# A change to a kernel

A Trainium2 kernel in raw Bass. Each change is traced through the code before it is run; then its result is given, and at the end why.

## The inputs

From the reference program:

~~~python
kernel_name = 'mk_seq_preln_d2_jaxref_r8_2b5cf1'
~~~

The reference program's inputs, by name, type and shape:

~~~text
L0_attn_x: float32 [1, 2048, 128]
L0_attn_wq: float32 [128, 1024]
L0_attn_wk: float32 [128, 1024]
L0_attn_wv: float32 [128, 1024]
L0_attn_wo: float32 [1024, 128]
L0_attn_ws1: float32 [128, 32]
L0_attn_bs1: float32 [32]
L0_attn_ws2: float32 [32, 1]
L0_attn_bs2: float32 [1]
L0_ffn_q_proj_w: float32 [128, 128]
L0_ffn_router_w: float32 [48, 128]
L0_ffn_aux_keys: float32 [512, 128]
L0_ffn_aux_values: float32 [512, 128]
L0_ffn_reliability_mask: float32 [512]
L0_ffn_unc_w1: float32 [32, 128]
L0_ffn_unc_b1: float32 [32]
L0_ffn_unc_w2: float32 [1, 32]
L0_ffn_unc_b2: float32 [1]
L0_ffn_gate_w1: float32 []
L0_ffn_gate_bias: float32 []
L1_attn_Wq: float32 [128, 128]
L1_attn_bq: float32 [128]
L1_attn_Wk: float32 [128, 128]
L1_attn_bk: float32 [128]
L1_attn_Wv: float32 [128, 128]
L1_attn_bv: float32 [128]
L1_attn_Wo: float32 [128, 128]
L1_attn_bo: float32 [128]
L1_ffn_alpha: float32 []
L1_ffn_w_gate: float32 [128, 8]
L1_ffn_b_gate: float32 [8]
L1_ffn_W1m: float32 [128, 512]
L1_ffn_b1m: float32 [512]
L1_ffn_W2m: float32 [512, 128]
L1_ffn_b2m: float32 [128]
L1_ffn_W1e: float32 [8, 128, 512]
L1_ffn_b1e: float32 [8, 512]
L1_ffn_W2e: float32 [8, 512, 128]
L1_ffn_b2e: float32 [8, 128]
~~~

## The kernel

This version passes the check below. Parts that the changes do not touch are left out, as marked.

~~~python
from contextlib import ExitStack
import numpy as np
import concourse.bass as bass
from concourse import mybir
F32 = mybir.dt.float32
BF16 = mybir.dt.bfloat16
F32R = mybir.dt.float32r
U32 = mybir.dt.uint32
ACT = mybir.ActivationFunctionType
ALU = mybir.AluOpType
AX_X = mybir.AxisListType.X
P = 128
N = 2048
D = 128
NT = N // P
BANK = 512
NC = N // BANK
TPB = BANK // P
# ... lines 19 to 25 left out
H1, HD1 = 16, 8
PARTS = 2
QROWS = PARTS * PARTS * HD1
KROWS = QROWS + PARTS
HALFP = P // 2
# ... lines 31 to 36 left out
def ln_block(nc, m, tag, first=False):
    with ExitStack() as ctx:
# ... lines 39 to 50 left out
        def _(sp):
# ... lines 52 to 54 left out
        def _(dve):
# ... lines 56 to 60 left out
            def variances(half, steps):
                own = slice(half * HALF, (half + 1) * HALF)
# ... lines 63 to 67 left out
            def invert(half):
                own = slice(half * HALF, (half + 1) * HALF)
# ... lines 70 to 86 left out
        def _(pool):
# ... lines 88 to 92 left out
        def _(act):
            for half in range(2):
                own = slice(half * HALF, (half + 1) * HALF)
                act.wait_ge(variance_steps, (2 * HALF + 1, 4 * HALF + 2)[half])
                nc.scalar.activation(m.std[:, own], m.rstd[:, own], ACT.Sqrt).then_inc(std_ready, 1)
            for c in range(NC):
                act.wait_ge(turned, c + 1)
                nc.scalar.activation(m.xnT[:, c * BANK:(c + 1) * BANK], m.psum[:, c, :], ACT.Copy)
        @block.tensor
        def _(pe):
            def keep_clock():
                nc.tensor.matmul(m.psum[:, NC, 0:P], m.ident[:, :], m.ones[:, :], start=True, stop=True)
            for step in range(2, 3 * HALF, 2):
                pe.wait_ge(variance_steps, step)
                keep_clock()
            for _ in range(FILLERS):
                keep_clock()
            for c in range(NC):
                pe.wait_ge(xn_ready, (TPB - 1) * (c + 1))
                pe.wait_ge(xn_pool_ready, c + 1)
                for i in range(TPB):
                    t = TPB * c + i
                    mm = nc.tensor.transpose(m.psum[:, c, i * P:(i + 1) * P], m.xn[:, t * D:(t + 1) * D], m.ident[:, :])
                mm.then_inc(turned, 1)
def setup_block(nc, m, a):
    with ExitStack() as ctx:
# ... lines 119 to 122 left out
        def _(sp):
            for half in range(2):
                own = slice(half * NT // 2, (half + 1) * NT // 2)
# ... lines 126 to 134 left out
        def _(dve):
# ... lines 136 to 140 left out
        def _(pool):
            nc.gpsimd.memset(m.ident[:, :], 0.0).then_inc(zeroed, 1)
# ... lines 143 to 152 left out
            nc.gpsimd.affine_select(out=m.ident[:, :], in_=m.ident[:, :], compare_op=ALU.not_equal, fill=1.0,
# ... lines 154 to 156 left out
            for part in range(2):
                for g0 in (0, P // 2):
                    rows = slice(g0, g0 + P // 2)
                    pool.wait_ge(patterned, 2 + 2 * (2 * part + g0 // (P // 2)))
                    i, w = m.split_ident[rows, part, :], m.split_mask[rows, part, :]
                    nc.gpsimd.affine_select(out=i, in_=i, compare_op=ALU.not_equal, fill=1.0,
                                            base=part * P // 2, pattern=[[-1, P]], channel_multiplier=1).then_inc(patterned, 1)
                    nc.gpsimd.affine_select(out=w, in_=w, compare_op=ALU.is_ge, fill=MASKED,
                                            base=part * P // 2, pattern=[[-1, P]], channel_multiplier=1).then_inc(patterned, 1)
def attn0_block(nc, m, a, loads):
    SCALE = HD0 ** -0.5
    TW = 3 * P
    with ExitStack() as ctx:
        def sb(name, shape, dt=F32):
            return ctx.enter_context(nc.sbuf_tensor(name, shape, dt))
        def sem(name):
            return ctx.enter_context(nc.semaphore(name))
# ... lines 174 to 196 left out
        low_ready = sem("low_ready")
# ... lines 198 to 200 left out
        v_ready, v_saved = sem("v_ready"), sem("v_saved")
# ... lines 202 to 223 left out
        def _(sp):
# ... lines 225 to 234 left out
            for r in range(0, LAST):
                for b in range(2):
                    sp.wait_ge(v_ready, r * 2 * NC + (b + 1) * NC)
# ... lines 238 to 243 left out
        def _(pe):
            nc.tensor.matmul(m.psum[0:UH, HIDDEN_B, 0:1], m.ws1[:, :], m.xnT[:, 0:1], start=True, stop=True).then_inc(score_hidden, 1)
# ... lines 246 to 249 left out
            def project(b, c, what, bank):
                if what == "v":
                    for i in range(TPB):
                        t = TPB * c + i
                        mm = nc.tensor.matmul(m.psum[:, bank, i * P:(i + 1) * P], m.xnT[:, t * P:(t + 1) * P],
                                              w_cur[:, b, 2, :], start=True, stop=True)
                    mm.then_inc(v_ready, 1)
                elif what == "q":
                    nc.tensor.matmul(m.psum[:, bank, :], w_cur[:, b, 0, :], m.xnT[:, c * BANK:(c + 1) * BANK],
                                     start=True, stop=True).then_inc(q_ready, 1)
                else:
                    nc.tensor.matmul(m.psum[:, bank, :], w_cur[:, b, 1, :], m.xnT[:, c * BANK:(c + 1) * BANK],
                                     start=True, stop=True).then_inc(k_ready, 1)
            def step(r, i, more=True):
                if i < ROUND or more:
# ... lines 265 to 271 left out
                    half = [slice(j * HD0, (j + 1) * HD0) for j in range(2)]
# ... lines 273 to 276 left out
                    for part in range(2):
                        for j in range(2):
                            mm = nc.tensor.matmul(m.psum[:, bank + j, 0:P], m.split_ident[half[j], part, :],
                                                  m.split_mask[half[j], part, :], start=False, stop=(part == 1))
                    mm.then_inc(scores_ready, 1)
                if job(i, more) and job(i, more)[1:] == (0, "q"):
                    q = job(i, more)[0]
                    pe.wait_ge(w_loaded[q % 2], (r + q // 2) * 48 + 48)
                    pe.wait_ge(v_saved, r * 2 * NC + q * NC)
                    project_globals(q % 2, J_B)
                w = i - 2
                if 0 <= w < ROUND or (w >= ROUND and more):
# ... lines 289 to 291 left out
                    for j in range(3):
                        mm = nc.tensor.transpose(m.psum[:, T_B, j * P:(j + 1) * P], pr[:, w % 4, j * P:(j + 1) * P],
                                                 m.ident[:, :])
                    mm.then_inc(pt_ready, 1)
                w = i - 3
                if 0 <= w < ROUND or (w >= ROUND and more):
                    b, s = w // NT % 2, w % NT
                    if s == 0:
                        pe.wait_ge(v_saved, r * 2 * NC + (w // NT + 1) * NC)
# ... lines 301 to 319 left out
                if job(i, more):
# ... lines 321 to 323 left out
                    elif what == "q":
                        pe.wait_ge(v_saved, r * 2 * NC + q * NC + c)
# ... lines 326 to 331 left out
            for c in range(NC):
# ... lines 333 to 338 left out
                if c >= 1:
                    pe.wait_ge(v_saved, c)
# ... lines 341 to 356 left out
        def _(dve):
            dve.sem_inc(y_added, 1)
            nc.vector.tensor_scalar(ws2r[:, :], m.ones[0:UH, :], m.ws2[:, 0:1], None, ALU.mult).then_inc(ws2_spread, 1)
            nc.vector.tensor_copy(gtok[:, 0:G0], m.xnT[:, 0:G0]).then_inc(token_copied, 1)
            nc.vector.tensor_copy(gtok[:, G0:2 * G0], m.xnT[:, 0:G0]).then_inc(token_copied, 1)
            def choose_token():
# ... lines 363 to 365 left out
                nc.vector.tensor_scalar(gate_m[:, :], gate_s[:, :], F32_LOW, None, ALU.is_lt).then_inc(low_ready, 1)
                dve.wait_ge(low_ready, 1)
                dve.wait_ge(token_copied, 2)
                for j in range(2):
                    nc.vector.copy_predicated(gtok[:, j * G0:j * G0 + 1], gate_m[:, :], m.xnT[:, G0:G0 + 1])\
# ... lines 371 to 384 left out
            def save_values(r, q, c, bank):
                dve.wait_ge(v_ready, r * 2 * NC + q * NC + c + 1)
                src = m.psum[:, bank, :].rearrange("p (t k) -> p t k", t=TPB)
                for j in range(2):
                    h = slice(j * HD0, (j + 1) * HD0)
                    mm = nc.vector.tensor_copy(vz[:, q % 2, j, TPB * c:TPB * (c + 1), h], src[:, :, h])
                mm.then_inc(v_saved, 1)
            def step(r, i, more=True):
# ... lines 393 to 418 left out
                if i % TPB == TPB - 1 and i > LAG:
# ... lines 420 to 422 left out
                    xg = m.x[:, g % NC * BANK:(g % NC + 1) * BANK]
# ... lines 424 to 439 left out
        def _(act):
            act.wait_ge(score_hidden, 1)
            nc.scalar.activation(gate_h[:, :], m.psum[0:UH, HIDDEN_B, 0:1], ACT.Gelu, bias=m.bs1[:, 0:1]).then_inc(score_gelu, 1)
            def save_queries(r, q, c):
                act.wait_ge(q_ready, r * 2 * NC + q * NC + c + 1)
                nc.scalar.activation(qs[:, q % 2, c * BANK:(c + 1) * BANK], m.psum[:, J_B, :],
                                     ACT.Copy, scale=SCALE).then_inc(q_saved, 1)
            def step(r, i, more=True):
# ... lines 448 to 462 left out
                if 0 <= w < ROUND or (w >= ROUND and more):
                    act.wait_ge(o_ready, r * ROUND + w + 1)
                    nc.scalar.activation(oT[:, w % 4, :], m.psum[:, O_B, 0:P], ACT.Copy).then_inc(o_saved, 1)
# ... lines 466 to 475 left out
        def _(pool):
            for p in range(0, PAIRS):
                for w in range(NT):
                    pool.wait_ge(rtotal_ready, p * NT + w + 1)
                    for cols, r in ((slice(0, 2 * P), slice(0, 2)), (slice(2 * P, 2 * WL), slice(2, 4))):
                        prw = pr[:, w % 4, cols].rearrange("p (j c) -> p j c", j=2)
# ... lines 482 to 484 left out
def memory_block(nc, m, a):
    REPLACED = -3e38
    REL_ROW = P // 2
    with ExitStack() as ctx:
        def sb(name, shape, dt=F32):
            return ctx.enter_context(nc.sbuf_tensor(name, shape, dt))
        def sem(name):
            return ctx.enter_context(nc.semaphore(name))
# ... lines 493 to 496 left out
        h1T = sb("h1T", [P, BANK])
# ... lines 498 to 526 left out
        def _(pe):
            nc.tensor.transpose(m.psum[:, 5, 0:P], m.qpT[:, :], m.ident[:, :]).then_inc(product_ready, 1)
            for c in range(NC):
                mm = nc.tensor.matmul(m.psum[c * UH:(c + 1) * UH, 4, :], m.uw1T[:, :], m.xnT[:, c * BANK:(c + 1) * BANK],
# ... lines 531 to 536 left out
            for c in range(NC):
                nc.tensor.matmul(m.psum[0:RD, c, :], routed[:, :], m.xnT[:, c * BANK:(c + 1) * BANK],
# ... lines 539 to 541 left out
            for s in range(NT + 3):
# ... lines 543 to 560 left out
                if 0 <= t < NT:
# ... lines 562 to 564 left out
                    for i in range(NKEY // P):
                        mm = nc.tensor.transpose(m.psum[:, 2 + t % 2, i * P:(i + 1) * P], wt[:, t % 2, i * P:(i + 1) * P],
                                                 m.ident[:, :])
# ... lines 568 to 580 left out
        def _(sp):
# ... lines 582 to 584 left out
        def _(pool):
# ... lines 586 to 591 left out
            for i, g0 in enumerate((0, HALFP)):
                edge = slice(g0 + QROWS, g0 + HALFP)
# ... lines 594 to 603 left out
        def _(dve):
# ... lines 605 to 609 left out
            for c in range(NC):
                dve.wait_ge(rq_ready, c + 2)
                nc.vector.tensor_copy(rqT[0:RD, c * BANK:(c + 1) * BANK], m.psum[0:RD, c, :]).then_inc(rq_saved, 1)
# ... lines 613 to 650 left out
                if 0 <= t < NT:
                    if t == 0:
                        dve.wait_ge(gate_ready, 1)
                    dve.wait_ge(wsum_ready, t + 1)
                    nc.vector.tensor_scalar(coef[:, t:t + 1], coef[:, t:t + 1], gate[:, t:t + 1], None, ALU.mult).then_inc(coef_ready, 1)
                t = s - 4
                if 0 <= t < NT:
                    dve.wait_ge(coef_ready, t + 1)
                    dve.wait_ge(agg_ready, t + 1)
                    dve.wait_ge(x_added, 1)
                    xt = m.x[:, t * D:(t + 1) * D]
                    nc.vector.scalar_tensor_tensor(xt, m.psum[:, 6 + t % 2, 0:D], coef[:, t:t + 1], xt,
                                                   ALU.mult, ALU.add).then_inc(y_added, 1)
                if s == 1:
                    gates()
        @block.scalar
        def _(act):
            act.wait_ge(product_ready, 1)
            nc.scalar.activation(qp[:, :], m.psum[:, 5, 0:P], ACT.Copy).then_inc(product_saved, 1)
            act.wait_ge(product_ready, 2)
            nc.scalar.activation(routed[:, :], m.psum[:, 6, 0:RD], ACT.Copy).then_inc(product_saved, 1)
            act.wait_ge(h1_ready, 1)
            nc.scalar.activation(h1T[:, :], m.psum[:, 4, :], ACT.Gelu, bias=m.ub1[:, 0:1]).then_inc(h1_saved, 1)
            def save_scores(t):
                act.wait_ge(sc_ready, t + 1)
                if t >= 4:
                    act.wait_ge(replaced, t - 3)
                nc.scalar.activation(sc[:, t % 4, :], m.psum[:, t % 2, :], ACT.Copy).then_inc(sc_saved, 1)
            save_scores(0)
            save_scores(1)
            act.wait_ge(var_ready, NT)
            nc.scalar.activation(logvar[:, :], mv[:, :, 1], ACT.Ln, bias=m.ones[:, 0:1], accum_out=logvar_sum[:, :])\
                .then_inc(logvar_ready, 1)
            act.wait_ge(learned_ready, 1)
            nc.scalar.activation(learned[:, :].rearrange("p (c i) -> p c i", i=TPB),
                                 m.psum[:, 5, 0:NT].rearrange("p (i c) -> p c i", c=NC), ACT.Sigmoid, bias=m.ub2[:, 0:1]).then_inc(sigmoid_ready, 1)
            for s in range(NT + 1):
                if s < NT:
                    act.wait_ge(nbest_ready, s + 1)
                    if s >= 2:
                        act.wait_ge(wt_ready, s - 1)
                    nc.scalar.activation(ex[:, s % 2, :], sc[:, s % 4, :], ACT.Exp, bias=nbest[:, s:s + 1]).then_inc(ex_ready, 1)
                if s == 1:
                    act.wait_ge(gate_step, 5)
                    nc.scalar.activation(gate[:, :], gate[:, :], ACT.Sigmoid, scale=m.gw[:, 0:1], bias=m.gb[:, 0:1])\
                        .then_inc(gate_ready, 1)
                t = s - 1
                if 0 <= t < NT:
                    act.wait_ge(wT_ready, t + 1)
                    if t >= 2:
                        act.wait_ge(agg_ready, t - 1)
                    nc.scalar.activation(wT[:, t % 2, :], m.psum[:, 2 + t % 2, :], ACT.Copy).then_inc(wT_saved, 1)
                if s + 2 < NT:
                    save_scores(s + 2)
def load_first(m, sp, u):
    i, c = 1 - u // NC, u % NC
    cols = slice(c * BANK, (c + 1) * BANK)
    sp.wait_ge(m.stored[u % 2], 16 * (u // 2 + 1))
    for j in range(PARTS):
        part = slice(HALFP + j * PARTS * HD1, HALFP + (j + 1) * PARTS * HD1)
        if i:
            sp.dma_start(m.kf[part, 0, cols].bitcast(F32), m.k_parts[:, 0:HD1, cols]).then_inc(m.first_k, 16)
        else:
            q = m.q_parts[j, 0:HD1, cols].rearrange("(o d) n -> o d n", o=1).broadcast_to([PARTS, HD1, BANK])
            sp.dma_start(m.qf[part, 0, cols].bitcast(F32), q).then_inc(m.first_q[c], 16)
def project1_block(nc, m, a):
    with ExitStack() as ctx:
        def sb(name, shape, dt=F32):
            return ctx.enter_context(nc.sbuf_tensor(name, shape, dt))
        def sem(name):
            return ctx.enter_context(nc.semaphore(name))
        wsw = sb("wsw", [P, 2, P])
        direct = sb("direct", [P, 2, BANK])
        partner = sb("partner", [P, 2, BANK])
        rot = sb("rot", [P, 3, BANK])
        parts = m.parts
        swapped = sem("swapped")
        qk_ready, partner_ready = sem("qk_ready"), sem("partner_ready")
        rot_ready, high_ready, low_ready = sem("rot_ready"), sem("high_ready"), sem("part_low_ready")
        v_ready, v_saved = sem("v1_ready"), sem("v1_saved")
# ... lines 731 to 736 stand in the diff
            for u in range(JOBS):
                i, c = 1 - u // NC, u % NC
                if u >= 3:
                    pe.wait_ge(partner_ready, u - 2)
                rhs = m.xnT[:, c * BANK:(c + 1) * BANK]
                nc.tensor.matmul(m.psum[:, 2 * (u % 3), :], weights[i][:, :], rhs, start=True, stop=True)
                nc.tensor.matmul(m.psum[:, 2 * (u % 3) + 1, :], wsw[:, i, :], rhs, start=True, stop=True).then_inc(qk_ready, 1)
            for c in range(NC):
                if c >= 2:
                    pe.wait_ge(v_saved, c - 1)
                for i in range(TPB):
                    t = c * TPB + i
# ... lines 749 to 754 stand in the diff
                src = weights[i][:, :].rearrange("p (f two) -> p f two", two=2)
                dst = wsw[:, i, :].rearrange("p (f two) -> p f two", two=2)
                for k in range(2):
                    nc.vector.tensor_copy(dst[:, :, k], src[:, :, 1 - k]).then_inc(swapped, 1)
            for u in range(JOBS):
                i, c = 1 - u // NC, u % NC
                dve.wait_ge(qk_ready, u + 1)
                if u >= 2:
                    dve.wait_ge(rot_ready, u - 1)
                cols = slice(c * BANK, (c + 1) * BANK)
                nc.vector.scalar_tensor_tensor(direct[:, u % 2, :], m.psum[:, 2 * (u % 3), :], biases[i][:, 0:1],
                                               m.cos[:, cols], ALU.add, ALU.mult)
                nc.vector.scalar_tensor_tensor(partner[:, u % 2, :], m.psum[:, 2 * (u % 3) + 1, :], biases_sw[i][:, 0:1],
                                               m.sin[:, cols], ALU.add, ALU.mult).then_inc(partner_ready, 1)
                dve.wait_ge(partner_ready, u + 1)
                if u >= 3:
                    dve.wait_ge(low_ready, u - 2)
                nc.vector.tensor_tensor(rot[:, u % 3, :], direct[:, u % 2, :], partner[:, u % 2, :], ALU.add).then_inc(rot_ready, 1)
        @block.scalar
        def _(act):
            for u in range(JOBS):
# ... lines 776 to 785 stand in the diff
                i, c = 1 - u // NC, u % NC
                pool.wait_ge(high_ready, u + 1)
                cols = slice(c * BANK, (c + 1) * BANK)
                nc.gpsimd.tensor_tensor(parts[:, i, 1, cols], rot[:, u % 3, :], parts[:, i, 0, cols].bitcast(F32),
                                        ALU.subtract).then_inc(low_ready, 1)
        @block.sync
        def _(sp):
            for u in range(JOBS):
                i, c = 1 - u // NC, u % NC
                cols = slice(c * BANK, (c + 1) * BANK)
                sp.wait_ge(low_ready, u + 1)
                sp.dma_start((m.q_parts, m.k_parts)[i].rearrange("s r n -> r s n")[:, :, cols],
                             parts[:, i, :, cols].bitcast(F32)).then_inc(m.stored[u % 2], 16)
                if u >= 1:
                    load_first(m, sp, u - 1)
def attn1_block(nc, m, a, loads):
    SCALE = HD1 ** -0.5
    with ExitStack() as ctx:
        def sb(name, shape, dt=F32):
            return ctx.enter_context(nc.sbuf_tensor(name, shape, dt))
        def sem(name):
            return ctx.enter_context(nc.semaphore(name))
        SLOTS = 2
        VB = 3
        qf, kf = m.qf, m.kf
        vx = sb("vx", [P, VB, NT, VCOLS])
        pb = sb("pb", [P, 3, NC, BANK])
        rowmax = sb("rowmax", [P, 2, NT, 2])
        nfull = sb("nfull", [P, NT])
        nparts = sb("nparts", [P, PARTS * NT], F32R)
        nT = sb("nT", [PARTS * NT, P], F32R)
        acc = sb("acc", [P, BANK])
        rlast = sb("rlast", [P, NT])
        rows_loaded = [sem(f"rows_loaded{b}") for b in range(SLOTS)]
        scores_loaded = [sem(f"scores_loaded{b}") for b in range(SLOTS)]
        vx_zeroed, vx_ready = sem("vx_zeroed"), sem("vx_ready")
        rows_ready, rows_reduced = sem("rows_ready"), sem("rows_reduced")
        nmax_ready, nhigh_ready, nparts_ready = sem("nmax_ready"), sem("nhigh_ready"), sem("nparts_ready")
        nT_ready, nT_saved, max_rows_loaded = sem("nT_ready"), sem("nT_saved"), sem("max_rows_loaded")
        st_ready, exp_ready, av_done = sem("st_ready"), sem("exp1_ready"), sem("av_done")
        acc_saved, att_moved = sem("acc_saved"), sem("att_moved")
        x_biased, inverted, divided = sem("x_biased"), sem("inverted"), sem("divided")
        o_ready, x_added = sem("o1_ready"), sem("o1_added")
        last_ready, rlast_ready, x_final = sem("last_ready"), sem("rlast_ready"), sem("x_final")
        stats_ready, moments_ready, var_ready = sem("stats3_ready"), sem("moments3_ready"), sem("var3_ready")
        std_ready, rstd_ready = sem("std3_ready"), sem("rstd3_ready")
        xn_ready, xn_pool_ready, turned = sem("xn3_ready"), sem("xn3_pool_ready"), sem("turned3")
        main_loaded = sem("main_loaded")
        block = ctx.enter_context(nc.Block())
        M_B, A_B = 0, 6
        MAXIMA = (0, 1, 2, 3)
        TURNING = (4, 5, 7)
        UNITS = NT * NC
        HALVES = 2 * NT
        HALF_B = BANK // 2
        LEAD = 12
        STEPS = H1 * NT
        LOAD = 16 * 2 * PARTS
        UNITS_OF_CHUNK = TPB * NC
# ... lines 845 to 850 stand in the diff
        mv = m.moments[:, :].rearrange("p (t c) -> p t c", c=2)
        halves = m.psum[:, :, :].rearrange("p b (i c) -> p (b i) c", i=2)
        FIRST_HALF = (0, 8, 12, 4)
        def last_out(t):
            return halves[:, FIRST_HALF[t // TPB] + t % TPB, :]
        SCORES, ROWS = slice(0, HALFP), slice(HALFP, P)
        def slot(h):
            return h % SLOTS
        bank_of, freed_by = {}, {}
        last_reader = {bank: None for bank in TURNING}
        def take(use, ring, reader, count):
            bank = ring[len(bank_of) % len(ring)]
            bank_of[use], freed_by[use] = bank, last_reader.get(bank, (rows_reduced, H1 * HALVES))
            last_reader[bank] = (reader, count)
        take(("max", 0), TURNING, nT_saved, 1)
        for s in range(STEPS):
            for c in range(NC):
                take((s, c), TURNING if s < STEPS - NT else TURNING + MAXIMA[0:2], exp_ready, s * NC + c + 1)
                if s % NT == NT - 2 and c == 1 and s // NT + 1 < H1:
                    take(("max", s // NT + 1), TURNING, nT_saved, s // NT + 2)
        @block.sync
        def _(sp):
            def load(h, half, loaded):
                b = slot(h)
                hd = slice(h * HD1, (h + 1) * HD1)
                for j in range(PARTS):
                    part = slice(half.start + j * PARTS * HD1, half.start + (j + 1) * PARTS * HD1)
                    q = m.q_parts[j, hd, :].rearrange("(o d) n -> o d n", o=1).broadcast_to([PARTS, HD1, N])
                    sp.dma_start(qf[part, b, :].bitcast(F32), q).then_inc(loaded[b], 16)
                    sp.dma_start(kf[part, b, :].bitcast(F32), m.k_parts[:, hd, :]).then_inc(loaded[b], 16)
            def load_rows(h):
                if h >= SLOTS:
                    sp.wait_ge(rows_reduced, (h - SLOTS + 1) * HALVES)
                load(h, ROWS, rows_loaded)
            def load_scores(h):
                if h >= SLOTS:
                    sp.wait_ge(av_done, (h - SLOTS + 1) * NT)
                load(h, SCORES, scores_loaded)
            def max_rows(h):
                b = slot(h)
                sp.wait_ge(nT_saved, h + 1)
                for j in range(PARTS):
                    sp.dma_start(qf[QROWS + j:QROWS + j + 1, b, :].bitcast(F32),
                                 nT[j * NT:(j + 1) * NT, :].bitcast(F32)).then_inc(max_rows_loaded, 16)
            def move_sums(h):
                sp.wait_ge(acc_saved, h + 1)
                for c in range(NC):
                    for dst, r in ((m.sumsT, c * VCOLS), (m.attT, c * VCOLS + HD1)):
                        sp.dma_start(dst[h * HD1:(h + 1) * HD1, c * BANK:(c + 1) * BANK], acc[r:r + HD1, :]).then_inc(att_moved, 16)
            sp.wait_ge(m.stored[0], 16 * NC)
            load_first(m, sp, 2 * NC - 1)
            load_rows(1)
            load_scores(0)
            max_rows(0)
            load_rows(2)
            load_scores(1)
            for h in range(H1 - 1):
                max_rows(h + 1)
                if h + 3 < H1:
                    load_rows(h + 3)
                if h + 2 < H1:
                    load_scores(h + 2)
                move_sums(h)
                if h == 0:
                    for dst, src in loads:
                        sp.dma_start(dst, src, allow_slow_non_contiguous=True).then_inc(main_loaded, 16)
            sp.wait_ge(att_moved, (H1 - 1) * MOVES)
            sp.wait_ge(main_loaded, 16 * len(loads))
        @block.tensor
        def _(pe):
            def rows(g, n):
                t, c, u = n // NC, n % NC, n // 2
                b = slot(g)
                if n == 0 and g == 0:
                    pe.wait_ge(m.first_k, 16 * PARTS * NC)
                if g == 0 and n % UNITS_OF_CHUNK == 0:
                    pe.wait_ge(m.first_q[n // UNITS_OF_CHUNK], 16 * PARTS)
                if n == 0 and g:
                    pe.wait_ge(rows_loaded[b], (g // SLOTS + b) * LOAD)
                if n % 2 == 0 and g * HALVES + u >= 2:
                    pe.wait_ge(rows_reduced, g * HALVES + u - 1)
                mm = nc.tensor.matmul(m.psum[:, M_B + (u % 2) * 2 + n % 2, :], qf[ROWS, b, t * P:(t + 1) * P],
                                      kf[ROWS, b, c * BANK:(c + 1) * BANK], start=True, stop=True)
                if n % 2:
                    mm.then_inc(rows_ready, 1)
            def free_bank(use):
                if freed_by[use]:
                    reader, count = freed_by[use]
                    pe.wait_ge(reader, count)
                return bank_of[use]
            def turn_max(g):
                bank = free_bank(("max", g))
                pe.wait_ge(nparts_ready, g + 1)
                nc.tensor.transpose(m.psum[0:PARTS * NT, bank, 0:P], nparts[:, :].bitcast(F32), m.ident[:, :]).then_inc(nT_ready, 1)
            def weigh(h, t, part):
                if part == 0:
                    pe.wait_ge(exp_ready, h * UNITS + (t + 1) * NC)
                    if t == 0:
# ... lines 949 to 960 stand in the diff
                b = slot(h)
                if t == 0:
                    pe.wait_ge(scores_loaded[b], (h // SLOTS + 1) * LOAD)
                    pe.wait_ge(max_rows_loaded, (h + 1) * 32)
                def scores(c):
                    bank = free_bank((s, c))
                    nc.tensor.matmul(m.psum[:, bank, :], kf[SCORES, b, t * P:(t + 1) * P],
                                     qf[SCORES, b, c * BANK:(c + 1) * BANK], start=True, stop=True).then_inc(st_ready, 1)
                for c in range(NC):
                    n = UNITS + LEAD + s * NC + c
                    if c != 1:
                        scores(c)
                    if n < H1 * UNITS:
                        rows(n // UNITS, n % UNITS)
                    if c == 1:
                        scores(c)
                        if s >= 2:
                            weigh((s - 2) // NT, (s - 2) % NT, 0)
                        if t == NT - 2 and h + 1 < H1:
                            turn_max(h + 1)
                    if c == NC - 1 and s >= 2:
                        weigh((s - 2) // NT, (s - 2) % NT, 1)
            def project_heads(c):
                if c == 0:
                    pe.wait_ge(rows_reduced, H1 * HALVES)
                pe.wait_ge(divided, c + 1)
                if c >= 2:
                    pe.wait_ge(x_added, c - 1)
                for i in range(TPB):
                    t = c * TPB + i
                    mm = nc.tensor.matmul(m.psum[:, OUT_B[c % 2], i * P:(i + 1) * P], m.attT[0:MOVED, t * P:(t + 1) * P],
                                          m.woT[0:MOVED, :], start=True, stop=True)
                mm.then_inc(o_ready, 1)
            def project_last(c):
                if c == 0:
                    pe.wait_ge(acc_saved, H1)
                if FIRST_HALF[c] // 2 in OUT_B:
                    pe.wait_ge(x_added, NC)
                rows_of = slice(c * VCOLS, (c + 1) * VCOLS)
                for i in range(TPB):
                    mm = nc.tensor.matmul(last_out(c * TPB + i)[:, 0:D + 1], acc[rows_of, i * P:(i + 1) * P],
                                          m.wo_last[rows_of, :], start=True, stop=True)
                mm.then_inc(last_ready, 1)
            def turn():
                pe.wait_ge(x_final, HALF)
                for step in range(2, 2 * HALF, 2):
                    pe.wait_ge(stats_ready, step)
                    nc.tensor.matmul(m.psum[:, 0, 0:P], m.ident[:, :], m.ones[:, :], start=True, stop=True)
                for _ in range(FILLERS):
                    nc.tensor.matmul(m.psum[:, 0, 0:P], m.ident[:, :], m.ones[:, :], start=True, stop=True)
                for c in range(NC):
                    pe.wait_ge(xn_ready, (TPB - 1) * (c + 1))
                    pe.wait_ge(xn_pool_ready, c + 1)
                    bank = FIRST_HALF[c] // 2
                    for i in range(TPB):
                        t = TPB * c + i
                        mm = nc.tensor.transpose(m.psum[:, bank, i * P:(i + 1) * P], m.xn[:, t * D:(t + 1) * D], m.ident[:, :])
# ... lines 1018 to 1031 stand in the diff
            weigh(H1 - 1, NT - 2, 1)
            project_heads(0)
            weigh(H1 - 1, NT - 1, 0)
            weigh(H1 - 1, NT - 1, 1)
            project_heads(1)
            project_heads(2)
            project_last(0)
            project_heads(3)
            for c in range(1, NC):
                project_last(c)
            turn()
        @block.vector
        def _(dve):
            def reduce_rows(v):
                g, u = v // HALVES, v % HALVES
                dve.wait_ge(rows_ready, v + 1)
                nc.vector.tensor_reduce(rowmax[:, g % 2, u // 2, u % 2:u % 2 + 1],
                                        m.psum[:, M_B + (u % 2) * 2:M_B + (u % 2) * 2 + 2, :].rearrange("p b c -> p (b c)"),
                                        AX_X, ALU.max).then_inc(rows_reduced, 1)
            def save_maxima(g):
                dve.wait_ge(rows_reduced, (g + 1) * HALVES)
                if g >= 1:
                    dve.wait_ge(nparts_ready, g)
                nc.vector.tensor_reduce(nfull[:, :], rowmax[:, g % 2, :, :], AX_X, ALU.max, negate=True).then_inc(nmax_ready, 1)
            for v in range(H1 * HALVES):
                reduce_rows(v)
                if v % HALVES == HALVES - 1:
                    save_maxima(v // HALVES)
            def divide(c):
                cols = slice(c * BANK, (c + 1) * BANK)
                nc.vector.reciprocal(m.sumsT[0:MOVED, cols], m.sumsT[0:MOVED, cols]).then_inc(inverted, 1)
                dve.wait_ge(inverted, c + 1)
                nc.vector.tensor_tensor(m.attT[0:MOVED, cols], m.attT[0:MOVED, cols], m.sumsT[0:MOVED, cols],
                                        ALU.mult).then_inc(divided, 1)
            def add(c):
                dve.wait_ge(o_ready, c + 1)
                xc = m.x[:, c * BANK:(c + 1) * BANK]
                nc.vector.tensor_tensor(xc, xc, m.psum[:, OUT_B[c % 2], :], ALU.add).then_inc(x_added, 1)
            def add_last_head(c):
                dve.wait_ge(last_ready, c + 1)
                dve.wait_ge(x_added, c + 1)
                own = slice(c * TPB, (c + 1) * TPB)
                nc.vector.reciprocal(rlast[:, own], halves[:, FIRST_HALF[c]:FIRST_HALF[c] + TPB, D]).then_inc(rlast_ready, 1)
                dve.wait_ge(rlast_ready, c + 1)
                for t in range(c * TPB, (c + 1) * TPB):
                    xt = m.x[:, t * D:(t + 1) * D]
                    nc.vector.scalar_tensor_tensor(xt, last_out(t)[:, 0:D], rlast[:, t:t + 1], xt, ALU.mult, ALU.add).then_inc(x_final, 1)
            def stats(half):
                dve.wait_ge(x_final, (half + 1) * HALF)
                for t in range(half * HALF, (half + 1) * HALF):
                    nc.vector.bn_stats(m.stats[:, t * 6:t * 6 + 6], m.x[:, t * D:(t + 1) * D]).then_inc(stats_ready, 1)
            def variances(half):
                own = slice(half * HALF, (half + 1) * HALF)
                dve.wait_ge(stats_ready, (half + 1) * HALF)
                for t in range(half * HALF, (half + 1) * HALF):
                    nc.vector.bn_aggr(m.moments[:, t * 2:t * 2 + 2], m.stats[:, t * 6:t * 6 + 6]).then_inc(moments_ready, 1)
                dve.wait_ge(moments_ready, (half + 1) * HALF)
                nc.vector.tensor_scalar(m.rstd[:, own], mv[:, own, 1], EPS, None, ALU.add).then_inc(var_ready, 1)
            def invert(half):
                own = slice(half * HALF, (half + 1) * HALF)
                dve.wait_ge(std_ready, half + 1)
                nc.vector.reciprocal(m.rstd[:, own], m.std[:, own]).then_inc(rstd_ready, 1)
            def normalise(half):
                dve.wait_ge(rstd_ready, half + 1)
                for t in range(half * HALF, (half + 1) * HALF):
                    if t % TPB != POOL_TILE:
                        nc.vector.tensor_scalar(m.xn[:, t * D:(t + 1) * D], m.x[:, t * D:(t + 1) * D],
                                                mv[:, t, 0:1], m.rstd[:, t:t + 1], ALU.subtract, ALU.mult).then_inc(xn_ready, 1)
            dve.wait_ge(att_moved, (H1 - 1) * MOVES)
            for c in range(NC):
                divide(c)
            dve.wait_ge(x_biased, 1)
            for c in range(NC - 1):
                add(c)
            add_last_head(0)
            add(NC - 1)
            add_last_head(1)
            stats(0)
            variances(0)
            add_last_head(2)
# ... lines 1112 to 1119 left out
        def _(act):
            def save_turned(g):
# ... lines 1122 to 1124 left out
                nc.scalar.activation(nT[:, :], m.psum[0:PARTS * NT, bank_of[("max", g)], 0:P], ACT.Copy).then_inc(nT_saved, 1)
            def save_sums(h):
# ... lines 1127 to 1129 left out
                nc.scalar.activation(acc[:, :], m.psum[:, A_B, :], ACT.Copy).then_inc(acc_saved, 1)
            save_turned(0)
            for s in range(STEPS):
                h, t = s // NT, s % NT
                for c in range(NC):
# ... lines 1135 to 1141 left out
                    if c == 1 and t == NT - 2 and h + 1 < H1:
                        save_turned(h + 1)
            save_sums(H1 - 1)
            for half in range(2):
                own = slice(half * HALF, (half + 1) * HALF)
                act.wait_ge(var_ready, half + 1)
                nc.scalar.activation(m.std[:, own], m.rstd[:, own], ACT.Sqrt).then_inc(std_ready, 1)
            for c in range(NC):
                act.wait_ge(turned, c + 1)
                nc.scalar.activation(m.xnT[:, c * BANK:(c + 1) * BANK], m.psum[:, FIRST_HALF[c] // 2, :], ACT.Copy,
                                     accum_out=m.xnT_sum[:, c:c + 1])
        @block.gpsimd
        def _(pool):
# ... lines 1155 to 1158 left out
            for h in range(H1):
# ... lines 1160 to 1162 left out
                nc.gpsimd.tensor_tensor(vx[:, h % VB, :, HD1:2 * HD1], m.v1[:, :, h * HD1:(h + 1) * HD1], bv, ALU.add).then_inc(vx_ready, 1)
                for g in (range(VB) if h == VB - 1 else (h,) if h >= VB else ()):
# ... lines 1165 to 1169 left out
                    nc.gpsimd.tensor_tensor(nparts[:, NT:PARTS * NT], nfull[:, :], nparts[:, 0:NT].bitcast(F32),
                                            ALU.subtract).then_inc(nparts_ready, 1)
                if h == H1 // 2:
# ... lines 1173 to 1182 left out
def experts_block(nc, m, a, out):
    K = NETS * HT
    with ExitStack() as ctx:
        def sb(name, shape, dt=F32):
            return ctx.enter_context(nc.sbuf_tensor(name, shape, dt))
        def sem(name):
            return ctx.enter_context(nc.semaphore(name))
# ... lines 1190 to 1192 left out
        hT = sb("hT", [P, 2, K, BANK])
# ... lines 1194 to 1215 left out
        HALF_B = BANK // 2
        @block.sync
        def _(sp):
# ... lines 1219 to 1236 left out
        def _(dve):
# ... lines 1238 to 1263 left out
            for c in range(2):
                dve.wait_ge(y_ready, c + 1)
                xc = m.x[:, c * BANK:(c + 1) * BANK]
# ... lines 1267 to 1272 left out
            for c in range(NC - 1):
                dve.wait_ge(y_ready, 2 + c + 1)
                xc = m.x[:, c * BANK:(c + 1) * BANK]
                nc.vector.tensor_tensor(xc, xc, m.psum[:, PARTS_Y[c], :], ALU.add).then_inc(y_added, 1)
            for half, bank in enumerate(LAST_Y):
                dve.wait_ge(y_ready, 2 + NC + half)
                cols = slice(half * HALF_B, (half + 1) * HALF_B)
                xh = m.x[:, (NC - 1) * BANK + half * HALF_B:(NC - 1) * BANK + (half + 1) * HALF_B]
                nc.vector.tensor_tensor(xh, xh, m.psum[:, bank, cols], ALU.add).then_inc(y_added, 1)
        @block.gpsimd
        def _(pool):
# ... lines 1284 to 1289 left out
        def _(act):
# ... lines 1291 to 1300 left out
        def _(pe):
# ... lines 1302 to 1304 left out
            def hidden(c, i):
                for k in range(HT):
# ... lines 1307 to 1309 left out
                    nc.tensor.matmul(m.psum[:, n % RING, :], w1[:, i, k * P:(k + 1) * P], m.xnT[:, c * BANK:(c + 1) * BANK],
# ... lines 1311 to 1348 left out
def build(nc, a, out):
    with ExitStack() as ctx:
        def sb(name, shape, dt=F32):
            return ctx.enter_context(nc.sbuf_tensor(name, shape, dt))
# ... lines 1353 to 1355 left out
        m.xnT = sb("xnT", [P, N])
# ... lines 1357 to 1360 left out
        m.ident = sb("ident", [P, P])
# ... lines 1362 to 1372 left out
        m.psum = ctx.enter_context(nc.psum_tensor("psum", [P, 8, BANK], F32))
# ... lines 1374 to 1392 left out
        cos_t = nc.inline_tensor(np.tile(np.cos(angle), (H1, 1)).astype(np.float32), "cos_table").ap()
        sin_t = nc.inline_tensor(np.tile(np.sin(angle) * sign, (H1, 1)).astype(np.float32), "sin_table").ap()
# ... lines 1395 to 1402 left out
        for c in range(NC):
            rows = slice(c * UH, (c + 1) * UH)
# ... lines 1405 to 1410 left out
        for c in range(NC):
            loads.append((m.wo_last[c * VCOLS + HD1:c * VCOLS + 2 * HD1, 0:D], a["L1_attn_Wo"][(H1 - 1) * HD1:H1 * HD1, :]))
        with ExitStack() as layer:
            def lb(name, shape, dt=F32):
                return layer.enter_context(nc.sbuf_tensor(name, shape, dt))
# ... lines 1416 to 1424 left out
        with ExitStack() as layer:
            def lb(name, shape, dt=F32):
                return layer.enter_context(nc.sbuf_tensor(name, shape, dt))
            m.qf, m.kf = lb("qf", [P, 2, N], F32R), lb("kf", [P, 2, N], F32R)
            m.fill = lb("fill", [P, BANK], F32R)
            m.parts = lb("parts", [P, 2, PARTS, N], F32R)
            m.stored = [layer.enter_context(nc.semaphore(f"parts_stored{i}")) for i in range(2)]
            m.first_k = layer.enter_context(nc.semaphore("first_k"))
            m.first_q = [layer.enter_context(nc.semaphore(f"first_q{c}")) for c in range(NC)]
            memory_block(nc, m, a)
            m.q_parts = nc.dram_tensor("q_parts", [PARTS, P, N], F32, kind="Internal").ap()
            m.k_parts = nc.dram_tensor("k_parts", [PARTS, P, N], F32, kind="Internal").ap()
            m.v1, m.attT, m.sumsT = lb("v1", [P, NT, D]), lb("attT", [P, N]), lb("sumsT", [P, N])
# ... lines 1438 to 1468 left out
~~~

## The check

Each version is built for the chip and then run in the instruction-level simulator with its race detector on. The run must end, and the outputs must be finite and agree with the reference within bounds. A version can fail by a data race, a semaphore race, a deadlock, NaN or inf, wrong values, a read of memory that it has not written, or a refusal by the build. The simulator fills memory that was never written with NaN and refuses most reads of bytes that still belong to an earlier tile.

## Change 1, to the kernel above

~~~diff
--- before.py
+++ after.py
@@ -731,6 +731,7 @@
         block = ctx.enter_context(nc.Block())
         weights, biases, biases_sw = (m.wqT, m.wkT), (m.bq, m.bk), (m.bqs, m.bks)
         JOBS = 2 * NC
+        FILL = 3
         @block.tensor
         def _(pe):
             pe.wait_ge(swapped, 4)
@@ -749,6 +750,10 @@
                     mm = nc.tensor.matmul(m.psum[:, 6 + c % 2, i * P:(i + 1) * P], m.xnT[:, t * P:(t + 1) * P], m.wvT[:, :],
                                           start=True, stop=True)
                 mm.then_inc(v_ready, 1)
+            for u in (JOBS - 2, JOBS - 1):
+                pe.wait_ge(low_ready, u + 1)
+                for _ in range(FILL):
+                    nc.tensor.matmul(m.psum[:, 4, :], m.ident[:, :], m.xnT[:, 0:BANK], start=True, stop=True)
         @block.vector
         def _(dve):
             for i in range(2):
@@ -776,10 +781,10 @@
                 i, c = 1 - u // NC, u % NC
                 act.wait_ge(rot_ready, u + 1)
                 nc.scalar.activation(parts[:, i, 0, c * BANK:(c + 1) * BANK], rot[:, u % 3, :], ACT.Copy).then_inc(high_ready, 1)
-            for c in range(NC):
-                act.wait_ge(v_ready, c + 1)
-                nc.scalar.activation(m.v1[:, c * TPB:(c + 1) * TPB, :].rearrange("p t d -> p (t d)"), m.psum[:, 6 + c % 2, :],
-                                     ACT.Copy).then_inc(v_saved, 1)
+                for c in {JOBS - 2: (0,), JOBS - 1: (1, 2, 3)}.get(u, ()):
+                    act.wait_ge(v_ready, c + 1)
+                    nc.scalar.activation(m.v1[:, c * TPB:(c + 1) * TPB, :].rearrange("p t d -> p (t d)"), m.psum[:, 6 + c % 2, :],
+                                         ACT.Copy).then_inc(v_saved, 1)
         @block.gpsimd
         def _(pool):
             for u in range(JOBS):
@@ -845,6 +850,7 @@
         MOVES = 16 * 2 * NC
         MOVED = (H1 - 1) * HD1
         OUT_B = (2, 3)
+        WARM, FILL = 8, 2
         HALF = NT // 2
         POOL_TILE = TPB - 1
         FILLERS = 6
@@ -949,12 +955,15 @@
                         if h >= 1:
                             pe.wait_ge(acc_saved, h)
                         pe.wait_ge(vx_ready, h + 1)
-                cols = slice(part * HALF_B, (part + 1) * HALF_B)
+                whole = h == H1 - 1
+                if whole and part == 1:
+                    return
+                cols = slice(0, BANK) if whole else slice(part * HALF_B, (part + 1) * HALF_B)
                 for c in range(NC):
                     mm = nc.tensor.matmul(m.psum[c * VCOLS:(c + 1) * VCOLS, A_B, cols], vx[:, h % VB, t, :],
                                           pb[:, (h * NT + t) % 3, c, cols], start=(t == 0 and part == 0),
-                                          stop=(t == NT - 1 and part == 1))
-                if part == 1:
+                                          stop=(t == NT - 1 and (part == 1 or whole)))
+                if part == 1 or whole:
                     mm.then_inc(av_done, 1)
             def step(s):
                 h, t = s // NT, s % NT
@@ -1018,14 +1027,21 @@
                     mm.then_inc(turned, 1)
             def keep_clock():
                 nc.tensor.matmul(m.psum[:, A_B, :], m.fill[SCORES, 0:P], m.fill[SCORES, :], start=True, stop=True)
+            for _ in range(WARM):
+                keep_clock()
+            pe.wait_ge(m.first_k, 16 * PARTS * NC)
+            for _ in range(WARM):
+                keep_clock()
             for n in range(UNITS):
                 rows(0, n)
-                keep_clock()
+                for _ in range(FILL):
+                    keep_clock()
             for n in range(LEAD):
                 if n == 8:
                     turn_max(0)
                 rows(1, n)
-                keep_clock()
+                for _ in range(FILL):
+                    keep_clock()
             for s in range(STEPS):
                 step(s)
             weigh(H1 - 1, NT - 2, 0)
~~~

### Trace

1. The diff, hunk by hunk.
- project1: `FILL = 3`, a Python constant.
- project1 PE: after the value matmuls, waits on `low_ready` for 7 and 8, each followed by three matmuls into PSUM bank 4 that read `m.ident` and `m.xnT[:, 0:BANK]`.
- project1 ACT: the copies into `m.v1` move from after the loop into trips u=6 (chunk 0) and u=7 (chunks 1, 2, 3). Touches banks 6 and 7, `v_ready`, `v_saved`, `high_ready`.
- attn1: `WARM, FILL = 8, 2`.
- attn1 `weigh`: for h=15, part 0 does all 512 columns of bank 6 and part 1 returns. Touches `av_done`, `pb`, `vx` and the start and stop flags.
- attn1 PE opening: 8 `keep_clock()`, a wait on `m.first_k` for 128, 8 more, then two `keep_clock()` per row unit in place of one.

2. Do the new waits of PE on `low_ready` close a cycle? `JOBS` is 8. Pool increments once per unit, 8 in all, so 7 and 8 are reachable counts. `low_ready` 8 needs `high_ready` 8, then `rot_ready` 8, then `qk_ready` 8, and PE issues the eighth `qk_ready` matmul before the value loop. DVE at u=7 waits `low_ready` 5 and `rot_ready` 6, both from earlier units. These links never reach PE's tail.

3. The moved ACT copies need a trace against PE. ACT at u=6 waits `rot_ready` 7, writes the high part, then waits `v_ready` 1. PE issues value chunk 0 only after its u=7 matmuls, which wait `partner_ready` 5. DVE gives that at u=4, after at most `rot_ready` 3 for the buffers, and its u=3 trip needed `low_ready` 1. None of these needs ACT beyond u=4, so `v_ready` 1 arrives.
PE then issues chunk 1 freely. Chunk 2 waits `v_saved` 1, given by ACT at u=6. Chunk 3 waits `v_saved` 2, given by ACT at u=7 after `rot_ready` 8. DVE needs only `qk_ready` 8, already issued, and the earlier counts for that. ACT increments `high_ready` to 8 before its u=7 value copies, so Pool is not held by them. The order closes with no cycle.

4. Does the inner `for c` spoil the outer c? It rebinds c after the high activation has used it, and `i, c = 1 - u // NC, u % NC` sets it anew each trip. The tuples (0,) and (1, 2, 3) cover four chunks once, in ascending order, so `v_saved` keeps its meaning: bank 6 for chunk 2 is rewritten after chunk 0 was read, bank 7 for chunk 3 after chunk 1.

5. Who else touches bank 4 near the fillers? Units use banks `2 * (u % 3)` and the next: u=5 has 4 and 5, u=6 has 0 and 1, u=7 has 2 and 3. The last reader of bank 4 is DVE's `direct` instruction of u=5. PE's wait for `low_ready` 7 implies `rot_ready` 7, and that add was issued after `dve.wait_ge(partner_ready, u + 1)` with u=6. The bank 4 read precedes the u=5 `partner` instruction in the strict FIFO of VectorE, and `partner_ready` 6 is covered. So the read has ended. ACT is then on banks 6 and 7 only, so no bank is shared.

6. Are the filler operands legal? `m.ident` is [128, 128] and `m.xnT[:, 0:BANK]` is [128, 512], both fp32 in SBUF; the output is 512 fp32 columns, exactly one bank. `xnT` was read by the projection in the same block, so it is written. Start is True, so nothing accumulates on old bits. These matmuls have no increment. The next use of bank 4 is the transpose of `turn_max(0)` on the same PE, and MATMULs complete in program order. ACT reads that bank only after `nT_ready`. `xnT` is rewritten by ACT at the end of attn1 after `turned`, much later on the same PE chain.

7. The first 8 `keep_clock()` now run before any wait in attn1. Is `m.fill` written by then? Its writer stands in left-out lines. In the version before the change, the first `keep_clock()` followed only `first_k` 128 and `first_q[0]` 32. Both come from DMAs issued in project1: u=0..3 give k and u=4 gives q chunk 0. An attn1 write of `fill` could not be ordered by them, and project1, printed whole, has no write. So the writer is in an earlier block. Project1's PE now also waits `low_ready` 8 from Pool, which puts PE after any earlier Pool write even without the block boundary. The rows and columns read are the same as before.

8. Bank 6 at that point: ACT reads value chunk 2 from bank 6 in project1, and PE never waits for `v_saved` 3. What orders the WARM writes? Only the boundary between the two `nc.Block()` scopes. The old first `keep_clock()` had nothing else either, since `first_k` and `first_q[0]` do not depend on the value copies. Project1 itself starts on banks 0 to 5 after only `swapped`, with ACT's copies of banks 0 to 3 into `m.xnT` in the `ln_block` before. Those copies have no increment; the boundary therefore has to order engine work across blocks. The early writes use that same ordering.

9. The new wait `pe.wait_ge(m.first_k, 16 * PARTS * NC)` asks 128. `load_first` with i=1 gives 4 units × 2 DMAs × 16 = 128, all issued in project1 trips u=1..4 of SP. `rows(0, 0)` asks the same again. No hang. Only the full total is waited for, so early completions of single engines cannot meet it.

10. Doubling `keep_clock()` in the unit loops writes bank 6 only, while `rows` uses banks 0 to 3 and `turn_max(0)` takes bank 4. The first `weigh` comes at s=2, later on PE, and starts with start=True in each quadrant. The dummies leave no trace.

11. `weigh` for h=15. At t=0, part 0 still waits `acc_saved` 15 and `vx_ready` 16 before the matmuls. `cols` is 0:512; each c writes quadrant c (32 rows, from four chunks over 128 partitions) of bank 6. Start is true only at t=0, and each first matmul clears its own bank × quadrant, so no chunk clears another. At t=7 all four accumulate. At t=15 stop is true. The sum per column holds the same sixteen terms.

12. Does part 0 have every input? It waits `exp_ready` for `h * UNITS + (t + 1) * NC`, for t=15 1024, which covers all four chunks of `pb` and all 512 columns of each. The old part 1 had no wait of its own, so none was dropped.

13. `av_done` counts: h=0..14 gives one per tile at part 1, 240; h=15 gives one at part 0, 16; total 256. The early return prevents a second one. The increment sits on the last of four matmuls, and in-order completion covers the other three, so `pb` slot reuse (s % 3) is safe at the earlier moment. `load_scores(15)` waits 14 × 16 = 224, reached in h=13, untouched. ACT's own waits before the `pb` writes and in `save_sums` are left out, but every count still means that tile's reads ended.

14. The tail: `weigh(H1 - 1, NT - 2, 1)` and `weigh(H1 - 1, NT - 1, 1)` return at once. `project_heads(0)` waits for `divided`, which needs `acc_saved` 15 through `move_sums(14)`, and that needs only the first 240 `av_done`. `project_last(0)` waits `acc_saved` 16, whose 256th `av_done` comes from `weigh(15, 15, 0)` issued before it. No cycle.

15. No fault was found. The riskiest new access is the opening run of `keep_clock()` writing bank 6 and reading `m.fill` with no wait in the block. It is closed by the block boundary that the old first `keep_clock()` already needed, with `pe.wait_ge(low_ready, u + 1)` in project1 as a further order for `fill` if Pool writes it. The forecast is a pass, with a small remainder for left-out ACT waits.

Verdict before the run: it passes the check (chance of passing: 92 in 100).

### Result

The version passed the check. It also gave the right result on a Trainium2 chip.

## Why change 1 passed

A near version failed with a semaphore race:

~~~text
SemaphoreRace: PE (I-7768) waits for semaphore $151 first_k >= 32, which can be met by SP (I-7369) (incremented it to 16), SP (I-7370) (incremented it to 32) and also by SP (I-7384) (incremented it to 112), SP (I-7385) (incremented it to 128): on hardware the wait may pass after either.
~~~

From that version to this one:

~~~diff
--- before.py
+++ after.py
@@ -732,4 +732,5 @@
         weights, biases, biases_sw = (m.wqT, m.wkT), (m.bq, m.bk), (m.bqs, m.bks)
         JOBS = 2 * NC
+        FILL = 3
         @block.tensor
         def _(pe):
@@ -750,4 +751,8 @@
                                           start=True, stop=True)
                 mm.then_inc(v_ready, 1)
+            for u in (JOBS - 2, JOBS - 1):
+                pe.wait_ge(low_ready, u + 1)
+                for _ in range(FILL):
+                    nc.tensor.matmul(m.psum[:, 4, :], m.ident[:, :], m.xnT[:, 0:BANK], start=True, stop=True)
         @block.vector
         def _(dve):
@@ -777,8 +782,8 @@
                 act.wait_ge(rot_ready, u + 1)
                 nc.scalar.activation(parts[:, i, 0, c * BANK:(c + 1) * BANK], rot[:, u % 3, :], ACT.Copy).then_inc(high_ready, 1)
-            for c in range(NC):
-                act.wait_ge(v_ready, c + 1)
-                nc.scalar.activation(m.v1[:, c * TPB:(c + 1) * TPB, :].rearrange("p t d -> p (t d)"), m.psum[:, 6 + c % 2, :],
-                                     ACT.Copy).then_inc(v_saved, 1)
+                for c in {JOBS - 2: (0,), JOBS - 1: (1, 2, 3)}.get(u, ()):
+                    act.wait_ge(v_ready, c + 1)
+                    nc.scalar.activation(m.v1[:, c * TPB:(c + 1) * TPB, :].rearrange("p t d -> p (t d)"), m.psum[:, 6 + c % 2, :],
+                                         ACT.Copy).then_inc(v_saved, 1)
         @block.gpsimd
         def _(pool):
@@ -1023,8 +1028,9 @@
             def keep_clock():
                 nc.tensor.matmul(m.psum[:, A_B, :], m.fill[SCORES, 0:P], m.fill[SCORES, :], start=True, stop=True)
-            for c in range(NC):
-                pe.wait_ge(m.first_k, 16 * PARTS * (c + 1))
-                for _ in range(WARM):
-                    keep_clock()
+            for _ in range(WARM):
+                keep_clock()
+            pe.wait_ge(m.first_k, 16 * PARTS * NC)
+            for _ in range(WARM):
+                keep_clock()
             for n in range(UNITS):
                 rows(0, n)
~~~

The easiest place to break was the warm-up on `m.first_k`. `load_first` adds 16 to that one semaphore from each of 2 DMAs for units 0 to 3. SP orders their issue, but does not wait for one unit's loads to land before issuing the next, so DMAs of more than one unit can be counting at once.

The near version waited for `16 * PARTS * (c + 1)`, that is 32, 64, 96 and 128. Its message says the wait for 32 can be met by the increments to 16 and 32, and also by those to 112 and 128. The eight increments make 128, so the first pair is likely unit 0's and the second likely unit 3's. The Trainium skill's DMA page gives the reason: DMAs in flight on one semaphore mix their engine completions, so a partial count names no transfer.

This version has one wait, `pe.wait_ge(m.first_k, 16 * PARTS * NC)`. 128 is the sum of all increments, so nothing less meets it. `rows(0, 0)` asks the same. Query chunks have a semaphore each, `m.first_q[c]`, waited at their full 32.

The other parts hold as well: `pe.wait_ge(low_ready, u + 1)` puts the bank 4 fillers after DVE's last read there, and the early return in `weigh` keeps one `av_done` per tile, 256 in all.

The trace in hindsight. The forecast was right. Step 9 decided it: eight increments of 16 make 128, and only that total is waited for. Step 15 ranked the opening writes to bank 6 as riskier, while the near version's message concerns the wait of step 9.

Step 8's "therefore has to order engine work" is an inference from a neighbouring block; the clean run answers it for the checker only. Step 7 rested on an unseen writer of `m.fill`, step 6 on ACT's unseen wait for `nT_ready`, step 11 on an unprinted `VCOLS` taken as 32, and steps 12 and 13 on ACT's unseen waits around `pb` and `acc`.

To carry over. When a warm-up or early start adds a wait on a semaphore that several DMAs in flight increment, check that it asks for the sum of all of them, or that each piece waited for has its own semaphore.
